# A change to a kernel

A Trainium2 kernel in Tile. Each change is traced through the code before it is run; then its result is given, and at the end why.

## The inputs

From the reference program:

~~~python
kernel_name = 'mk_xattn_seq_d4_seqx_r4_b829f0'
~~~

The reference program's inputs, by name, type and shape:

~~~text
x: float32 [8, 100, 512]
ctx_2048: float32 [8, 361, 512]
mask_Bx1xSxS2_ff0: float32 [8, 1, 100, 361]
L0_xattn_Wq: float32 [512, 512]
L0_xattn_bq: float32 [512]
L0_xattn_Wk: float32 [512, 128]
L0_xattn_bk: float32 [128]
L0_xattn_Wv: float32 [512, 128]
L0_xattn_bv: float32 [128]
L0_xattn_Wo: float32 [512, 512]
L0_xattn_bo: float32 [512]
L0_xattn_gamma: float32 [512]
L0_xattn_beta: float32 [512]
L1_xattn_ln1_w: float32 [512]
L1_xattn_ln1_b: float32 [512]
L1_xattn_ln2_w: float32 [512]
L1_xattn_ln2_b: float32 [512]
L1_xattn_maa_x: float32 [512]
L1_xattn_maa_w: float32 [512]
L1_xattn_maa_k: float32 [512]
L1_xattn_maa_v: float32 [512]
L1_xattn_maa_r: float32 [512]
L1_xattn_maa_g: float32 [512]
L1_xattn_maa_w1: float32 [512, 160]
L1_xattn_maa_w2: float32 [5, 32, 512]
L1_xattn_time_decay: float32 [512]
L1_xattn_decay_w1: float32 [512, 64]
L1_xattn_decay_w2: float32 [64, 512]
L1_xattn_faaaa: float32 [32, 16, 1]
L1_xattn_Wr: float32 [512, 512]
L1_xattn_Wk: float32 [512, 512]
L1_xattn_Wv: float32 [512, 512]
L1_xattn_Wg: float32 [512, 512]
L1_xattn_Wo: float32 [512, 512]
L1_xattn_gn_w: float32 [512]
L1_xattn_gn_b: float32 [512]
L1_xattn_fmaa_k: float32 [512]
L1_xattn_fmaa_r: float32 [512]
L1_xattn_fWk: float32 [512, 512]
L1_xattn_fWr: float32 [512, 512]
L1_xattn_fWv: float32 [512, 512]
L2_xattn_w_q: float32 [512, 512]
L2_xattn_w_k: float32 [512, 512]
L2_xattn_w_v: float32 [512, 512]
L2_xattn_w_o: float32 [512, 512]
L2_xattn_alpha: float32 []
L3_xattn_ln1_scale: float32 [512]
L3_xattn_ln1_offset: float32 [512]
L3_xattn_wq1: float32 [512, 2048]
L3_xattn_bq1: float32 [2048]
L3_xattn_wk1: float32 [512, 2048]
L3_xattn_bk1: float32 [2048]
L3_xattn_wv1: float32 [512, 2048]
L3_xattn_bv1: float32 [2048]
L3_xattn_wo1: float32 [2048, 512]
L3_xattn_bo1: float32 [512]
L3_xattn_bias_k1: float32 [1, 1, 16, 128]
L3_xattn_bias_v1: float32 [1, 1, 16, 128]
L3_xattn_ln2_scale: float32 [512]
L3_xattn_ln2_offset: float32 [512]
L3_xattn_wq2: float32 [512, 2048]
L3_xattn_bq2: float32 [2048]
L3_xattn_wk2: float32 [512, 2048]
L3_xattn_bk2: float32 [2048]
L3_xattn_wv2: float32 [512, 2048]
L3_xattn_bv2: float32 [2048]
L3_xattn_wo2: float32 [2048, 512]
L3_xattn_bo2: float32 [512]
L3_xattn_bias_k2: float32 [1, 1, 16, 128]
L3_xattn_bias_v2: float32 [1, 1, 16, 128]
L3_xattn_ln_mlp_scale: float32 [512]
L3_xattn_ln_mlp_offset: float32 [512]
L3_xattn_w_fc1: float32 [512, 2048]
L3_xattn_b_fc1: float32 [2048]
L3_xattn_w_fc2: float32 [2048, 512]
L3_xattn_b_fc2: float32 [512]
~~~

## The kernel

This version passes the check below. Parts that the changes do not touch are left out, as marked.

~~~python
from contextlib import ExitStack
import numpy as np
import concourse.bass as bass
import concourse.tile as tile
from concourse import mybir
from concourse._compat import with_exitstack
from concourse.masks import make_identity
F32 = mybir.dt.float32
AF = mybir.ActivationFunctionType
ALU = mybir.AluOpType
AX = mybir.AxisListType
PSUM = bass.MemoryType.PSUM
P = 128
B, L, C, S = 8, 100, 512, 361
T = B * L
NC = C // P
HB = B // 2
HT = HB * L
BLK = ((0, 128), (128, 128), (256, S - 256))
KB = 121
FLT_MAX = 3.4028234663852886e38
PV = [
# ... lines 23 to 33 left out
PV_AT, PV_N = {}, 0
# ... lines 35 to 37 left out
RV = [
# ... lines 39 to 41 left out
RV_AT, RV_N = {}, 0
# ... lines 43 to 46 left out
def kernel_body(ctx: ExitStack, tc: tile.TileContext, d: dict, out: bass.AP):
    nc = tc.nc
    const = ctx.enter_context(tc.tile_pool(name="const", bufs=1))
    xpool = ctx.enter_context(tc.tile_pool(name="xres", bufs=1))
    ident = const.tile([P, P], F32, tag="ident", name="ident")
    make_identity(nc, ident)
    pv = const.tile([P, PV_N], F32, tag="pv", name="pv")
    nc.sync.dma_start(out=pv, in_=d["pvec"])
    eps6 = const.tile([P, 1], F32, tag="eps6", name="eps6")
    nc.vector.memset(eps6, 1e-6)
    eps5 = const.tile([P, 1], F32, tag="eps5", name="eps5")
    nc.vector.memset(eps5, 1e-5)
    alpha = const.tile([P, 1], F32, tag="alpha", name="alpha")
    mv = const.tile([L, B, 2], F32, tag="mv", name="mv")
    rstd = const.tile([L, B], F32, tag="rstd", name="rstd")
    def col(name, c):
        at = PV_AT[name] + c
        return pv[:, at : at + 1]
    def row_bcast(dst, name, parts, lo=0, n=None):
        at, size = RV_AT[name]
        n = size if n is None else n
        nc.sync.dma_start(out=dst, in_=d["rvec"][0:1, at + lo : at + lo + n].to_broadcast([parts, n]))
    row_bcast(alpha, "L2_xattn_alpha", P)
    x = [xpool.tile([L, C], F32, tag=f"x{b}", name=f"x{b}") for b in range(B)]
    def load(pool, name, k, n, tag, lo=None):
        t = pool.tile([P, k, n], F32, tag=tag, name=tag)
        src = d[name] if lo is None else d[name][:, lo : lo + n]
        nc.sync.dma_start(out=t, in_=src.rearrange("(c p) n -> p c n", p=P))
        return t
    def mm_sum(dst, pairs):
        for i, (lt, r) in enumerate(pairs):
            nc.tensor.matmul(dst, lhsT=lt, rhs=r, start=(i == 0), stop=(i == len(pairs) - 1))
    def stats(pool, b, into=None):
        st = pool.tile([L, 6], F32, tag="bnst", name="bnst")
        nc.vector.bn_stats(st, x[b])
        nc.vector.bn_aggr((mv if into is None else into)[:, b, :], st)
    def finish_stats(eps):
        nc.scalar.activation(rstd, mv[:, :, 1], AF.Sqrt, bias=eps[:L], scale=1.0)
        nc.vector.reciprocal(rstd, rstd)
    def normalized(dst, b):
        nc.vector.tensor_scalar(
            dst, x[b], mv[:, b, 0:1], rstd[:, b : b + 1], ALU.subtract, ALU.mult
        )
    def layer_norm_half(dst, h, pool, psum, tag, scale, offset, bufs=2):
# ... lines 91 to 96 left out
        for i, b in enumerate(bs):
            t = pool.tile([L, C], F32, tag="xhat", name="xhat", bufs=bufs)
            normalized(t, b)
            pt = psum.tile([P, 512], F32, tag=tag, name="pt")
# ... lines 101 to 107 left out
    NH = 16
    prep = ctx.enter_context(tc.tile_pool(name="prep", bufs=1))
    def new_hT():
        return prep.tile([P, NC, HT], F32, tag="hT", name="hT")
    def prepare(layer, tmp, into):
        wx = prep.tile([P, NC, NH], F32, tag=f"wx{layer}", name="wx")
        hv = tmp.tile([NH, 3, P], F32, tag="hv", name="hv", bufs=1)
# ... lines 115 to 118 left out
        dkd = folded.tile([NH, P], F32, tag=f"dk{layer}", name="dkd")
        nc.sync.dma_start(out=dkd, in_=dk)
        nc.vector.tensor_tensor(hv[:, 1], dk, hv[:, 2], ALU.mult)
        ch = prep.tile([NH, 1], F32, tag=f"ch{layer}", name="ch")
        nc.vector.tensor_reduce(ch, hv[:, 1], AX.X, ALU.add)
        dv = prep.tile([P, NH], F32, tag=f"dv{layer}", name="dv")
        at, bt = PV_AT[f"L3_xattn_bias_v{layer}"], PV_AT[f"L3_xattn_bv{layer}"]
# ... lines 126 to 128 left out
        for h in range(NH + 2):
            if h < NH:
                wq = tmp.tile([P, NC, P], F32, tag="wqx", name="wqx", bufs=3)
                nc.sync.dma_start(out=wq, in_=d[f"L3_xattn_wq{layer}"][h])
                kb = tmp.tile([P, P], F32, tag="kb", name="kb", bufs=3)
# ... lines 134 to 146 left out
    folded = ctx.enter_context(tc.tile_pool(name="folded", bufs=1, space=bass.MemoryType.DRAM))
    carry = wctx.enter_context(tc.tile_pool(name="carry", bufs=1))
    mv1 = const.tile([L, B, 2], F32, tag="mv1", name="mv1")
    rstd1 = const.tile([L, B], F32, tag="rstd1", name="rstd1")
    groups = ((0, 1, 2, 3), (4, 5, 6), (7,))
    wpool = wctx.enter_context(tc.tile_pool(name="w", bufs=4))
    rows0, factors, UB = [], [], 2
    def fold_chunk(c, left, right, dst, pf, pool):
        mm_sum(pf, [(left[:, i, c * P : (c + 1) * P], right[:, i, :]) for i in range(NC)])
        t = pool.tile([P, C], F32, tag="rr", name="fo", bufs=1)
        nc.scalar.copy(t, pf)
        nc.sync.dma_start(out=dst[:, c, :], in_=t)
    wqk_d = folded.tile([P, NC, C], F32, tag="wqk", name="wqk_d")
    wvo_d = folded.tile([P, NC, C], F32, tag="wvo", name="wvo_d")
    with ExitStack() as es:
        p1 = es.enter_context(tc.tile_pool(name="l0_1", bufs=1))
        p2 = es.enter_context(tc.tile_pool(name="l0_2", bufs=2))
        p4 = es.enter_context(tc.tile_pool(name="l0_4", bufs=4))
        ps = es.enter_context(tc.tile_pool(name="l0_ps", bufs=2, space=PSUM))
        NPAIR, PROWS, QR = 4, 800, 115
        row_tiles = [(r, min(QR, PROWS - r)) for r in range(0, PROWS, QR)]
        HV = 17
        keys3 = (0, KB, S - KB)
        wk = load(p1, "L0_xattn_Wk", NC, P, "wk")
        qmask = p1.tile([P, 2], F32, tag="qmask", name="qmask")
        nc.sync.dma_start(out=qmask, in_=d["qmask"])
        kT = p1.tile([P, B, S], F32, tag="kT", name="kT")
        v = p1.tile([KB, B, 3, 8 * HV + 16], F32, tag="v", name="v")
        nc.gpsimd.memset(v, 1.0)
        qb = p1.tile([P, 4, 2], F32, tag="qb", name="qb")
# ... lines 177 to 179 left out
        wv = bv = wq = wo = xT = bo = gamma = beta = None
        turn0 = [0]
        def evict0(o, i):
            turn0[0] += 1
            if turn0[0] % 2:
                nc.scalar.copy(o, i)
            else:
                nc.vector.tensor_copy(o, i)
        def keys_values(b):
            cx = p2.tile([P, NC, S], F32, tag="cx", name="cx")
            nc.sync.dma_start(
                out=cx, in_=d["ctxT"][:, b * S : (b + 1) * S].rearrange("(c p) s -> p c s", p=P)
            )
            nonlocal wv, bv, wq, wo, xT, bo, gamma, beta
            if b == 0:
                wq = load(wpool, "L0_xattn_Wq", NC, C, "w")
                xT = p1.tile([P, NC, T], F32, tag="xT", name="xT")
                nc.sync.dma_start(out=xT, in_=d["xT"].rearrange("(c p) t -> p c t", p=P))
                wv = load(p1, "L0_xattn_Wv", NC, P, "wv")
                bv = p1.tile([P, P], F32, tag="bv", name="bv")
                row_bcast(bv, "L0_xattn_bv", P)
            if b == 1:
                for i in range(B):
                    nc.sync.dma_start(out=x[i], in_=d["x"][i])
                wo = load(wpool, "L0_xattn_Wo", NC, C, "w")
                bo = p1.tile([L, C], F32, tag="bo", name="bo")
                row_bcast(bo, "L0_xattn_bo", L)
                gamma = p1.tile([L, C], F32, tag="gamma", name="gamma")
                row_bcast(gamma, "L0_xattn_gamma", L)
                beta = p1.tile([L, C], F32, tag="beta", name="beta")
                row_bcast(beta, "L0_xattn_beta", L)
            if b == 2:
                factors.extend(load(wpool, f"L2_xattn_w_{j}", NC, C, "w") for j in "qk")
            pk = ps.tile([P, 512], F32, tag="av", name="pk")
            mm_sum(pk[:, :S], [(wk[:, c, :], cx[:, c, :]) for c in range(NC)])
            nc.scalar.activation(kT[:, b, :], pk[:, :S], AF.Identity, bias=col("L0_xattn_bk", 0), scale=1.0)
            yield
            pw = ps.tile([P, 512], F32, tag="av", name="pw")
            for k, lo in enumerate(keys3):
                mm_sum(pw[:KB, k * P : (k + 1) * P], [(cx[:, c, lo : lo + KB], wv[:, c, :]) for c in range(NC)])
            for k in range(3):
                nc.vector.tensor_tensor(
                    v[:, b, k, : 8 * HV].rearrange("p (h e) -> p h e", e=HV)[:, :, :16],
                    pw[:KB, k * P : (k + 1) * P].rearrange("p (h e) -> p h e", e=16),
                    bv[:KB].rearrange("p (h e) -> p h e", e=16),
                    ALU.add,
                )
            nc.gpsimd.memset(v[: 3 * KB - S, b, 2, :], 0.0)
        def queries(b, qz):
            for g in range(4):
                if g == 2:
                    yield
                pq = ps.tile([P, 512], F32, tag="av", name="pq")
                mm_sum(
                    pq[:, : 2 * L],
                    [(wq[:, c, g * P : (g + 1) * P], xT[:, c, b * L : (b + 2) * L]) for c in range(NC)],
                )
                src = pq[:, : 2 * L].rearrange("p (b l) -> p b l", l=L)
                nc.scalar.activation(
                    qz[:, :, 0, g, :], src, AF.Identity, bias=qb[:, g, 0:1], scale=qmask[:, 0:1]
                )
                nc.vector.tensor_scalar(
                    qz[:, :, 1, g, :], src, qmask[:, 1:2], qb[:, g, 1:2], ALU.mult, ALU.add
                )
        def masks(b):
            tiles = []
            for r0, n in row_tiles:
                mk = p2.tile([QR, S], F32, tag="mask", name="mask", bufs=6)
                tiles.append(mk)
                done, lo = 0, r0 % L
                while done < n:
                    m = min(n - done, L - lo)
                    nc.sync.dma_start(
                        out=mk[done : done + m], in_=d["mask_Bx1xSxS2_ff0"][b, 0, lo : lo + m]
                    )
                    done, lo = done + m, 0
            return tiles
        def scores(b, t, qz):
            r0, n = row_tiles[t]
            banks = []
            for p in range(NPAIR):
                ch = slice(32 * p, 32 * p + 32)
                sc = ps.tile([P, 512], F32, tag="sc", name="sc", bufs=4)
# ... lines 263 to 269 left out
        def softmaxed(t, sc, mk):
            n = row_tiles[t][1]
            pr = p4.tile([QR, S], F32, tag="pr", name="pr", bufs=6)
            nm = p4.tile([QR, 1], F32, tag="nm", name="nm", bufs=6)
            nc.vector.tensor_tensor_reduce(
                out=pr[:n], in0=sc[:n, :S], in1=mk[t][:n], scale=-1.0, scalar=FLT_MAX,
                op0=ALU.add, op1=ALU.min, accum_out=nm[:n],
            )
            nc.scalar.activation(pr[:n], pr[:n], AF.Exp, bias=nm[:n], scale=-1.0)
            return pr
        def turned(t, p, pr, at):
            r0, n = row_tiles[t]
            pt = ps.tile([P, 512], F32, tag="tp", name="pt")
            for k, lo in enumerate(keys3):
                nc.tensor.transpose(pt[:KB, k * n : (k + 1) * n], pr[:n, lo : lo + KB], ident[:n, :n])
            def copied():
                turn0[0] = p
                evict0(at[:, :, r0 : r0 + n], pt[:KB, : 3 * n].rearrange("p (k r) -> p k r", r=n))
            return copied
        def finish(bs):
            cols = slice(bs[0], bs[-1] + 1)
            nc.scalar.activation(rstd[:, cols], mv[:, cols, 1], AF.Sqrt, bias=eps6[:L], scale=1.0)
            nc.vector.reciprocal(rstd[:, cols], rstd[:, cols])
            for b in bs:
                yield
                nc.vector.scalar_tensor_tensor(x[b], x[b], mv[:, b, 0:1], gamma, ALU.subtract, ALU.mult)
                nc.vector.scalar_tensor_tensor(x[b], x[b], rstd[:, b : b + 1], beta, ALU.mult, ALU.add)
                stats(p2, b, mv1)
            nc.scalar.activation(rstd1[:, cols], mv1[:, cols, 1], AF.Sqrt, bias=eps5[:L], scale=1.0)
            nc.vector.reciprocal(rstd1[:, cols], rstd1[:, cols])
        def values(b, par, ats, y):
            av = ps.tile([P, 512], F32, tag="av", name="av")
            for k in range(3):
                for p in range(NPAIR):
                    lo = (2 * p + par) * HV
                    nc.tensor.matmul(
                        av[32 * p : 32 * p + 32, :HT], lhsT=v[:, b, k, lo : lo + 32],
                        rhs=ats[p][:, k, par * HT : (par + 1) * HT], start=(k == 0), stop=(k == 2),
                    )
            ac = p2.tile([P, HT], F32, tag="ac", name="ac", bufs=1)
            evict0(ac, av[:, :HT])
            yield
            pt = ps.tile([P, 512], F32, tag="av", name="pty")
            for g in range(4):
                nc.tensor.transpose(pt[:L, g * P : (g + 1) * P], ac[:, g * L : (g + 1) * L], ident)
            parts = pt[:L].rearrange("l (g p e) -> l g p e", g=4, e=32)
            rs = p2.tile([L, 4, NPAIR], F32, tag="rs", name="rs")
            nc.vector.reciprocal(rs, parts[:, :, :, 16])
            out4 = y.rearrange("l (p a g e) -> l a g p e", a=2, g=4, e=16)[:, par]
            nc.vector.tensor_tensor(
                out4, parts[:, :, :, :16], rs.unsqueeze(3).to_broadcast([L, 4, NPAIR, 16]), ALU.mult
            )
            if par == 0:
                return
            yield
            pt = ps.tile([P, 512], F32, tag="av", name="pty")
            for c in range(NC):
                nc.tensor.transpose(pt[:, c * L : (c + 1) * L], y[:, c * P : (c + 1) * P], ident[:L, :L])
            yT = p2.tile([P, NC, L], F32, tag="yT", name="yT", bufs=1)
            nc.scalar.copy(yT.rearrange("p c l -> p (c l)"), pt[:, :HT])
            yield
            po = ps.tile([P, 512], F32, tag="av", name="po")
            mm_sum(po[:L, :], [(yT[:, c, :], wo[:, c, :]) for c in range(NC)])
            nc.gpsimd.tensor_tensor(x[b], x[b], bo, ALU.add)
            nc.vector.tensor_tensor(x[b], po[:L, :], x[b], ALU.add)
            stats(p2, b)
            for bs in groups:
                if b == bs[-1]:
                    yield from finish(bs)
        steps, qzs = [], {}
        def advance():
            for g in list(steps):
                try:
                    next(g)
                except StopIteration:
                    steps.remove(g)
        def added_keys():
            for layer in (1, 2):
                yield from prepare(layer, p2, added)
        adding = added_keys()
        def first_rows():
            nb = carry.tile([L, UB], F32, tag="nb0", name="nb0")
            nc.vector.scalar_tensor_tensor(nb, mv1[:, :UB, 0], -1.0, rstd1[:, :UB], ALU.mult, ALU.mult)
            for b in range(UB):
                t = carry.tile([L, C], F32, tag="xhat", name="xhat", bufs=2)
                nc.scalar.activation(t, x[b], AF.Identity, scale=rstd1[:, b : b + 1], bias=nb[:, b : b + 1])
                rows0.append(t)
        def start(gen):
            steps.append(gen)
        def whole(gen):
            for _ in gen:
                pass
        def new_queries(b):
            qzs[b] = p2.tile([P, 2, 2, 4, L], F32, tag="qz", name="qz")
            return queries(b, qzs[b])
        ordered = {mybir.EngineType.PE, mybir.EngineType.DVE, mybir.EngineType.Activation}
        with tc.manual_schedule(engines=ordered):
            whole(keys_values(0))
            whole(new_queries(0))
            before = None
            for b in range(B):
                mk = masks(b)
                ats = [p2.tile([KB, 3, PROWS], F32, tag="at", name="at", bufs=4) for _ in range(NPAIR)]
                y = p2.tile([L, C], F32, tag="y", name="y", bufs=1)
                for t in range(len(row_tiles)):
                    banks = scores(b, t, qzs[b - b % 2])
                    if t == 1 and b > 0:
                        last = values(b - 1, 1, *late)
                        next(last)
                        start(last)
                    copies = []
                    if before is not None:
                        copies = [turned(before[0], p, before[1][p], before[2][p]) for p in range(2)]
                        copies[0]()
                    prs = [softmaxed(t, banks[p], mk) for p in range(NPAIR)]
                    for copied in copies[1:]:
                        copied()
# ... lines 387 to 389 left out
                    if before is not None:
                        for p in range(2, NPAIR):
                            turned(before[0], p, before[1][p], before[2][p])()
                    before = (t, prs, ats)
                    if b == B - 1 and t == 4:
                        first_rows()
                    if t == 1 and b + 1 < B:
                        start(keys_values(b + 1))
                    if t == 4:
                        start(values(b, 0, ats, y))
                    if t == 5 and b % 2 == 0 and b + 2 < B:
                        start(new_queries(b + 2))
                late = (ats, y)
            for p in range(NPAIR):
                if p == 0:
                    fold_chunk(0, *factors, wqk_d, ps.tile([P, 512], F32, tag="av", name="pf"), p2)
# ... lines 406 to 410 left out
    UT, L1 = UB * L, L + 1
    L1_ORDERED = {mybir.EngineType.PE}
    with ExitStack() as es:
        p1 = es.enter_context(tc.tile_pool(name="l1_1", bufs=1))
        pb = es.enter_context(tc.tile_pool(name="l1_2", bufs=2))
        ps = es.enter_context(tc.tile_pool(name="l1_ps", bufs=2, space=PSUM))
        early = ExitStack()
        pp1 = early.enter_context(tc.tile_pool(name="l1_3", bufs=1))
        rep = es.enter_context(tc.tile_pool(name="l1_rep", bufs=2, space=bass.MemoryType.DRAM))
        def const_tile(name, shape, src=None, pool=p1):
            t = pool.tile(shape, F32, tag=name, name=name)
            nc.sync.dma_start(out=t, in_=d[name] if src is None else src)
            return t
# ... lines 424 to 437 left out
        def bank(name="pm", tag="m", bufs=3):
            return ps.tile([P, 512], F32, tag=tag, name=name, bufs=bufs)
        def two(t):
            return t[:, : 2 * UT].rearrange("p (c t) -> p c t", c=2)
        def wide(name, bufs=5):
            return pp1.tile([P, NC, UT], F32, tag="mix", name=name, bufs=bufs)
        def split(t):
            return t.rearrange("p c (b l) -> p c b l", l=L)
        def normed(u, means, rs, scale, offset, out):
            if not out:
                out.append(pb.tile([P, NC, UT], F32, tag="xu", name="xu", bufs=3))
            xu = out[0]
            pair = [bank("pn") for _ in range(2)]
            us = slice(u * UB, (u + 1) * UB)
            nb = pb.tile([L, UB], F32, tag="nb", name="nb")
            nc.vector.scalar_tensor_tensor(nb, means[:, us, 0], -1.0, rs[:, us], ALU.mult, ALU.mult)
            for i in range(UB):
                b = u * UB + i
                if rows0:
                    t = rows0.pop(0)
                else:
                    t = carry.tile([L, C], F32, tag="xhat", name="xhat", bufs=2)
                    nc.scalar.activation(t, x[b], AF.Identity, scale=rs[:, b : b + 1], bias=nb[:, i : i + 1])
                for c in range(NC):
                    at = (c % 2) * UT + i * L
                    nc.tensor.transpose(pair[c // 2][:, at : at + L], t[:, c * P : (c + 1) * P], ident[:L, :L])
            for c in range(NC):
                nc.scalar.activation(
                    xu[:, c], two(pair[c // 2])[:, c % 2], AF.Identity, scale=col(scale, c), bias=col(offset, c)
                )
            yield
        def shifted(u, xu, which):
            sx = pb.tile([P, NC, UT], F32, tag="sx", name="sx")
            s4, d4 = split(xu), split(sx)
            nc.gpsimd.tensor_tensor(d4[:, :, :, 1:L], s4[:, :, :, 0 : L - 1], s4[:, :, :, 1:L], ALU.subtract)
            nc.gpsimd.tensor_tensor(
                d4[:, :, :, 0], first[:, which, :, u * UB : (u + 1) * UB], s4[:, :, :, 0], ALU.subtract
            )
            return sx
        def mixed_by(m, sx, xu, name):
            for c in range(NC):
                nc.vector.scalar_tensor_tensor(m[:, c], sx[:, c], col(name, c), xu[:, c], ALU.mult, ALU.add)
        def through(w, m, evict_to):
            for h in range(2):
                pp = bank("pp")
                for i in range(2):
                    c = 2 * h + i
                    mm_sum(two(pp)[:, i], [(w[:, k, c * P : (c + 1) * P], m[:, k]) for k in range(NC)])
                evict_to(slice(2 * h, 2 * h + 2), two(pp))
                yield
        def prescan(u, out):
            got = []
            yield from normed(u, mv1, rstd1, "L1_xattn_ln1_w", "L1_xattn_ln1_b", got)
            xu = got[0]
            sx = shifted(u, xu, 1)
            yield
            m = wide("mix")
# ... lines 495 to 500 left out
            ta = pp1.tile([P, UT], F32, tag="ta", name="ta", bufs=1)
            tb = pp1.tile([64, UT], F32, tag="tb", name="tb", bufs=1)[:32]
# ... lines 503 to 541 left out
            wT = pb.tile([P, NC, UB, L1], F32, tag="w", name="wT")
# ... lines 543 to 546 left out
            dt = pp1.tile([64, UT], F32, tag="tb", name="dt", bufs=1)
# ... lines 548 to 550 left out
            for which, lead in (("v", 0.0), ("k", 1.0)):
                t = pb.tile([P, NC, UB, L1], F32, tag=which, name=which)
# ... lines 553 to 557 left out
                if which == "v":
                    vd = rep.tile([NC, 8, 4, 4, UB * L1], F32, tag="vd", name="vd")
# ... lines 560 to 566 left out
            r = pb.tile([P, NC, UT], F32, tag="r", name="r")
# ... lines 568 to 585 left out
            g = pb.tile([P, NC, UT], F32, tag="g", name="g", bufs=2)
            out["g"] = g
            yield from through(wts["g"], mg, lambda cs, pp: nc.scalar.activation(g[:, cs], pp, AF.Silu))
        def decays(u, c):
            wd = pb.tile([P, 4, UB * L1], F32, tag="wd", name="wd", bufs=1)
            nc.scalar.copy(
                wd, ready[u]["w"][:, c].rearrange("p b l -> p (b l)").unsqueeze(1).to_broadcast([P, 4, UB * L1])
            )
            return wd
        def spread_values(u, c, i):
            va = pb.tile([P, 4, UB, L1], F32, tag="va", name="va", bufs=3)
            nc.sync.dma_start(
                out=va.rearrange("p q b l -> p (q b l)"),
                in_=ready[u]["vd"][c, :, i].rearrange("h q t -> h (q t)").unsqueeze(1).to_broadcast([8, 16, 4 * UB * L1]),
            )
            return va
        def to_psum(u, c, i, va):
            a = ps.tile([P, 2, 512], F32, tag="a", name="a")
            a = a.rearrange("p k n -> p (k n)")[:, : 4 * UB * L1]
            nc.scalar.copy(a, va.rearrange("p q b l -> p (q b l)"))
            nc.scalar.copy(a.rearrange("p (q l) -> p q l", l=L1)[:, :, 0], s0[:, c, u, i])
            return a
        def states(u, c, i, a, wd):
# ... lines 609 to 612 left out
            st = pb.tile([P, 4, UB, L1], F32, tag="st", name="st", bufs=3)
# ... lines 614 to 621 left out
        def gather_heads(i, st, py):
            for q in range(4):
                nc.tensor.matmul(
                    py[32 * q : 32 * q + 32].rearrange("p (b l) -> p b l", l=L), lhsT=gather[:, i], rhs=st[:, q], start=(i == 0), stop=(i == 3)
                )
        def own_token(u, c):
            k, r, v, y = (ready[u][j] for j in "krvy")
            pu = bank("pu")
            for i in range(2):
                ruk = pb.tile([P, UT], F32, tag="ruk", name="ruk")
# ... lines 632 to 639 left out
        def head_norms(u, c, py):
# ... lines 641 to 648 left out
            sq = pb.tile([P, 2, UT], F32, tag="sq", name="sq", bufs=1)
# ... lines 650 to 657 left out
        def after(u):
# ... lines 659 to 682 left out
            nc.scalar.activation(rstd[:, cols], mv[:, cols, 1], AF.Sqrt, bias=eps5[:L], scale=1.0)
            nc.vector.reciprocal(rstd[:, cols], rstd[:, cols])
            yield
            got = []
            yield from normed(u, mv, rstd, "L1_xattn_ln2_w", "L1_xattn_ln2_b", got)
            xu = got[0]
            sx = shifted(u, xu, 0)
            yield
            xk, xr, kk = y, sx, xu
# ... lines 692 to 696 left out
            for i, b in enumerate(bs):
# ... lines 698 to 700 left out
                rr = pb.tile([P, C], F32, tag="rr", name="rr", bufs=1)[:L]
# ... lines 702 to 709 left out
        def mixing(u, pool, wqk, wvo, tags):
            bs = range(u * UB, (u + 1) * UB)
            xT, qk = (pb.tile([P, NC * UB * n], F32, tag=tag, name=tag) for tag, n in tags)
            xT, qk = (t[:, : NC * UT].rearrange("p (c t) -> p c t", c=NC) for t in (xT, qk))
            loaded = []
            for b in bs:
                cx = pool.tile([P, NC, S], F32, tag="cx", name="cx")
# ... lines 717 to 719 left out
                cr = pool.tile([P, 3, C], F32, tag="cr", name="cr")
# ... lines 721 to 736 left out
            for i, b in enumerate(bs):
                sc = bank("sc")
                mm_sum(sc[:L, :S], [(qk[:, c, i * L : (i + 1) * L], loaded[i][0][:, c, :]) for c in range(NC)])
                nm = pool.tile([L, 1], F32, tag="nm", name="nm")
                nc.vector.tensor_reduce(nm, sc[:L, :S], AX.X, ALU.max, negate=True)
                pr = pool.tile([L, S], F32, tag="pr", name="pr")
                ss = pool.tile([L, 1], F32, tag="ss", name="ss")
# ... lines 744 to 748 left out
            for i, b in enumerate(bs):
# ... lines 750 to 754 left out
                at = pool.tile([P, 3, L], F32, tag="probT", name="probT")
# ... lines 756 to 776 left out
        NU, STEPS = B // UB, 4 * NC
        ready = [{} for _ in range(NU)]
        running = []
        def begin(gen, rate=1.0):
            running.append([gen, rate, 0.0])
        def advance():
            for item in list(running):
                item[2] += item[1]
                while item[2] > 0.99:
                    item[2] -= 1.0
                    try:
                        next(item[0])
                    except StopIteration:
                        running.remove(item)
                        break
        def last_norm(u):
            for b in range(u * UB, (u + 1) * UB):
                stats(pb, b)
            cols = slice(u * UB, (u + 1) * UB)
            nc.scalar.activation(rstd[:, cols], mv[:, cols, 1], AF.Sqrt, bias=eps5[:L], scale=1.0)
            nc.vector.reciprocal(rstd[:, cols], rstd[:, cols])
            yield
            dst = third[3][:, :, u * UT : (u + 1) * UT]
            yield from normed(u, mv, rstd, "L3_xattn_ln1_scale", "L3_xattn_ln1_offset", [dst])
        def first_unit():
            yield from mixing(0, *third[:3], (("r", L), ("w", L1)))
            yield from last_norm(0)
        def following(u):
            yield
            yield
            yield
            yield from after(u)
            if u > 0:
                yield from mixing(u, *third[:3], (("r", L), ("w", L1)) if u % 2 == 0 else (("v", L1), ("k", L1)))
            if u == 1:
                yield from last_norm(1)
        third = []
        with tc.manual_schedule(engines=L1_ORDERED):
# ... lines 815 to 824 left out
            for n in range(NU * STEPS + 1):
                u, c, i = n // STEPS, n % STEPS // 4, n % 4
                if u < NU:
                    if n % STEPS == 0:
                        ready[u]["y"] = pb.tile([P, NC, UT], F32, tag="y", name="y")
                        ready[u]["sd"] = pb.tile([P, UT], F32, tag="sd", name="sd", bufs=1)
                    if n in (9, 11, 13, 15):
                        fold_chunk((n - 9) // 2, *others, wvo_d, bank("pf"), pb)
                    if n == 15:
                        wfr = load(p1, "L1_xattn_fWr", NC, C, "wfr")
                        wfv = load(p1, "L1_xattn_fWv", NC, C, "wfv")
                    if n % STEPS == STEPS // 2 and u + 2 < NU:
                        begin(preparing[u + 1])
# ... lines 838 to 849 left out
                if late is not None:
                    lu, lc, li, lst = late
                    if lc % 2 == 0 and li == 0:
                        py = ps.tile([P, 512], F32, tag="py", name="py", bufs=1)
# ... lines 854 to 859 left out
                if n == 3 * STEPS - 3:
                    assert not any(item[0] in preparing for item in running)
                    early.close()
                    third.append(es.enter_context(tc.tile_pool(name="l2", bufs=2)))
                    for src in (wqk_d, wvo_d):
                        t = wpool.tile([P, NC, C], F32, tag="w", name="w")
# ... lines 866 to 873 left out
    ROWS = NH * L
    TR = 124
    tiles_of_rows = [(r, min(TR, ROWS - r)) for r in range(0, ROWS, TR)]
    NT = len(tiles_of_rows)
    blocks = (range(0, 3), range(3, 6), range(6, 9), range(9, 13))
    qscale = 1.0 / float(np.sqrt(np.float32(P)))
    with ExitStack() as es:
        big = es.enter_context(tc.tile_pool(name="l3_big", bufs=1))
        p2 = es.enter_context(tc.tile_pool(name="l3_2", bufs=2))
        p4 = es.enter_context(tc.tile_pool(name="l3_4", bufs=3))
        one = es.enter_context(tc.tile_pool(name="l3_1", bufs=1))
        pw = es.enter_context(tc.tile_pool(name="l3_w", bufs=4))
        ps = es.enter_context(tc.tile_pool(name="l3_ps", bufs=2, space=PSUM))
        dram = es.enter_context(tc.tile_pool(name="l3_dram", bufs=2, space=bass.MemoryType.DRAM))
        qz = big.tile([P, HB, NC, ROWS], F32, tag="qz", name="qz")
        probs = [big.tile([P, 3 * KB], F32, tag=f"pr{i}", name=f"pr{i}") for i in range(3)]
# ... lines 890 to 892 left out
        def evict(o, i):
            turn[0] += 1
            if turn[0] % 2:
                nc.scalar.copy(o, i)
            else:
                nc.vector.tensor_copy(o, i)
        def head_tile(name, layer, h, tag, shape):
            t = pw.tile(shape, F32, tag=tag, name=tag)
            nc.sync.dma_start(out=t, in_=d[f"L3_xattn_{name}{layer}"][h])
            return t
        def added_scores(hT, er, wx, ch):
            pe = ps.tile([P, 512], F32, tag="sc", name="pe")
            mm_sum(pe[:NH, :HT], [(wx[:, c, :], hT[:, c, :]) for c in range(NC)])
            eT = p2.tile([NH, HT], F32, tag="q", name="eT", bufs=3)
            nc.vector.tensor_scalar(eT, pe[:NH, :HT], ch, qscale, ALU.add, ALU.mult)
            ed = dram.tile([HB, ROWS], F32, tag="ed", name="ed")
# ... lines 909 to 915 left out
            pt = ps.tile([P, 512], F32, tag="sc", name="pt")
            nc.tensor.transpose(pt[:TR, : NT * HB], er, ident[: NT * HB, : NT * HB])
            ep = p2.tile([TR, NT * HB], F32, tag="ep", name="ep", bufs=1)
            nc.vector.tensor_copy(ep, pt[:TR, : NT * HB])
            return ep
        def project_queries(layer, hT, added):
            ep, ahead = None, None
            er = p2.tile([NT * HB, TR], F32, tag="er", name="er", bufs=1)
            nc.gpsimd.memset(er, 0.0)
            def through_keys(h, q, wk):
                for c in range(NC):
                    pk = ps.tile([P, 512], F32, tag=("mm", "sc")[c % 2], name="pk", bufs=2)
                    nc.tensor.matmul(pk[:, :HT], lhsT=wk[:, c * P : (c + 1) * P], rhs=q, start=True, stop=True)
                    evict(qz[:, :, c, h * L : (h + 1) * L], pk[:, :HT].rearrange("p (b l) -> p b l", l=L))
            for h in range(NH):
                wq = head_tile("wq", layer, h, "wa", [P, NC, P])
                wk = head_tile("wk", layer, h, "wb", [P, C])
                pq = ps.tile([P, 512], F32, tag="z", name="pq", bufs=2)
                mm_sum(pq[:, :HT], [(wq[:, c, :], hT[:, c, :]) for c in range(NC)])
                q = p2.tile([P, HT], F32, tag="q", name="q", bufs=3)
# ... lines 936 to 945 left out
        def attend(b, i, ep, pd):
            cT = p2.tile([P, NC, S], F32, tag="cT", name="cT")
            nc.sync.dma_start(out=cT, in_=d["ctxTb"][b])
            cr = p2.tile([KB, 3, C], F32, tag="cr", name="cr")
            nc.sync.dma_start(out=cr, in_=d["ctxR"][b])
            for block in blocks:
                r0 = tiles_of_rows[block[0]][0]
                n = sum(tiles_of_rows[t][1] for t in block)
                at = p2.tile([KB, 3, 484], F32, tag="at", name="at")
                for t in block:
                    lo, r = tiles_of_rows[t]
                    sc = ps.tile([P, 512], F32, tag="sc", name="sc")
# ... lines 958 to 960 left out
                    nm = p4.tile([P, 1], F32, tag="nm", name="nm")
                    nc.vector.tensor_reduce(nm[:r], sc[:r, : S + 1], AX.X, ALU.max, negate=True)
                    pr = probs[(i * NT + t) % 3]
                    ss = p4.tile([P, 1], F32, tag="ss", name="ss")
# ... lines 965 to 969 left out
                    pt = ps.tile([P, 512], F32, tag="tp", name="pt")
# ... lines 971 to 978 left out
                for c in range(NC):
                    pz = ps.tile([P, 512], F32, tag="z", name="pz")
# ... lines 981 to 988 left out
        def project_outputs(layer, half, pd, dv):
            oT = big.tile([P, NC, HT], F32, tag="oT", name="oT")
            heads, wos = [], []
            for h in range(NH):
                wv = head_tile("wv", layer, h, "wa", [P, NC, P])
                wos.append(head_tile("wo", layer, h, "wb", [P, C]))
                u = p2.tile([P, HB, L], F32, tag="u", name="u")
# ... lines 996 to 1001 left out
                pa = ps.tile([P, 512], F32, tag="mm", name="pa", bufs=2)
                mm_sum(pa[:, :HT], [(wv[:, c, :], qz[:, :, c, h * L : (h + 1) * L]) for c in range(NC)])
                aT = p2.tile([P, HT], F32, tag="aT", name="aT", bufs=3)
                nc.vector.tensor_tensor(aT, pa[:, :HT], u.rearrange("p b l -> p (b l)"), ALU.add)
                heads.append(aT)
                if h % 2 == 1:
                    for c in range(NC):
                        po = ps.tile([P, 512], F32, tag="mm", name="po", bufs=2)
# ... lines 1010 to 1019 left out
            for i in range(HB):
                b = half * HB + i
                pt = ps.tile([P, 512], F32, tag="tp", name="pt")
# ... lines 1023 to 1025 left out
        def normalize(layer, half):
            hT = new_hT()
            layer_norm_half(hT, half, p2, ps, "tp", f"L3_xattn_ln{layer}_scale", f"L3_xattn_ln{layer}_offset")
            return hT
        steps = [(layer, half) for layer in (1, 2) for half in range(2)]
        hT = third[3]
        for n, (layer, half) in enumerate(steps):
            wx, ch, dv = added[layer]
            ep = project_queries(layer, hT, (wx, ch))
            pd = dram.tile([HB, ROWS], F32, tag="pd", name="pd")
# ... lines 1036 to 1039 left out
    FF = 2048
    with ExitStack() as es:
        p1 = es.enter_context(tc.tile_pool(name="mlp_1", bufs=1))
        p2 = es.enter_context(tc.tile_pool(name="mlp_2", bufs=2))
        p4 = es.enter_context(tc.tile_pool(name="mlp_4", bufs=4))
        ps = es.enter_context(tc.tile_pool(name="mlp_ps", bufs=2, space=PSUM))
        w1 = [load(p1, "L3_xattn_w_fc1", NC, C, f"fc1_{i}", lo=i * C) for i in range(FF // C)]
        w2 = p1.tile([P, FF // P, C], F32, tag="fc2", name="fc2")
        nc.sync.dma_start(out=w2, in_=d["L3_xattn_w_fc2"].rearrange("(c p) n -> p c n", p=P))
        halves = [hT, p1.tile([P, NC, HT], F32, tag="hT1", name="hT1")]
        for h in range(2):
# ... lines 1051 to 1055 left out
            gT = p2.tile([P, FF // P, HT], F32, tag="gT", name="gT")
            for f in range(FF // P):
                i, lo = f // NC, (f % NC) * P
                pp = ps.tile([P, 512], F32, tag="a", name="pp", bufs=4)
                mm_sum(pp[:, :HT], [(w1[i][:, c, lo : lo + P], halves[h][:, c, :]) for c in range(NC)])
                nc.scalar.activation(gT[:, f, :], pp[:, :HT], AF.Gelu, bias=col("L3_xattn_b_fc1", f), scale=1.0)
            for c in range(NC):
                cs = slice(c * P, (c + 1) * P)
                po = ps.tile([P, 512], F32, tag="b", name="po")
                mm_sum(po[:, :HT], [(w2[:, f, cs], gT[:, f, :]) for f in range(FF // P)])
                oT = p2.tile([P, HT], F32, tag="oT", name="oT")
                nc.scalar.activation(oT, po[:, :HT], AF.Identity, bias=col("L3_xattn_b_fc2", c), scale=1.0)
                pt = ps.tile([P, 512], F32, tag="t", name="pt")
# ... lines 1069 to 1085 left out
    def by_group(w):
        return w.reshape(-1, 8, 4, 16).transpose(0, 2, 1, 3).reshape(-1, C)
# ... lines 1088 to 1094 left out
        rows = [a[f"L3_xattn_{n}{i}"].reshape(16, P) for n in ("bias_k", "bk", "bq")]
# ... lines 1096 to 1104 left out
    def by_key(w):
        return w.reshape(-1, NC, 8, 16).transpose(0, 1, 3, 2).reshape(-1, C)
# ... lines 1107 to 1135 left out
def kernel(**inputs):
# ... lines 1137 to 1140 left out
    for name, arr in _layouts(inputs).items():
        arrays[f"in_{name}"] = arr
        aps[name] = nc.dram_tensor(f"in_{name}", arr.shape, mybir.dt.from_np(arr.dtype), kind="ExternalInput").ap()
    out = nc.dram_tensor("out_0", (B, L, C), F32, kind="ExternalOutput").ap()
# ... lines 1145 to 1149 left out
~~~

## The check

Each version is built for the chip and then run in the instruction-level simulator with its race detector on. The run must end, and the outputs must be finite and agree with the reference within bounds. A version can fail by a data race, a semaphore race, a deadlock, NaN or inf, wrong values, a read of memory that it has not written, or a refusal by the build. The simulator fills memory that was never written with NaN and refuses most reads of bytes that still belong to an earlier tile. Tile gives a tile its slot at its first write; tiles of one tag take their slots in the order in which the code first writes them, while other ready work may be reordered; a deadlock over slots is found when the kernel is built. The race detector takes semaphore waits and drains, with what follows from them, as order. Queue order serves between TensorE's matmuls and transposes, except in the row-tile case below; on another engine it does not order a compute instruction's write after an earlier compute instruction's read, whatever the distance. It also counts as data races, when nothing orders them, two engines on one PSUM bank and 32-partition quadrant, reads included; two matmuls from different row tiles of one tiling mode into one bank and quadrant; and two Pool instructions in which different Q7 cores both read or both write the same 16 partitions, the cores being counted from each operand's start partition. A wait on an engine's compute instruction covers its earlier compute instructions. Most reads of SBUF or PSUM bytes last written under another tensor's name are refused, padding included.

## Change 1, to the kernel above

~~~diff
--- before.py
+++ after.py
@@ -185,20 +185,23 @@
                 nc.scalar.copy(o, i)
             else:
                 nc.vector.tensor_copy(o, i)
-        def keys_values(b):
+        contexts = {}
+        def keys(b):
             cx = p2.tile([P, NC, S], F32, tag="cx", name="cx")
             nc.sync.dma_start(
                 out=cx, in_=d["ctxT"][:, b * S : (b + 1) * S].rearrange("(c p) s -> p c s", p=P)
             )
+            contexts[b] = cx
             nonlocal wv, bv, wq, wo, xT, bo, gamma, beta
             if b == 0:
                 wq = load(wpool, "L0_xattn_Wq", NC, C, "w")
                 xT = p1.tile([P, NC, T], F32, tag="xT", name="xT")
-                nc.sync.dma_start(out=xT, in_=d["xT"].rearrange("(c p) t -> p c t", p=P))
-                wv = load(p1, "L0_xattn_Wv", NC, P, "wv")
-                bv = p1.tile([P, P], F32, tag="bv", name="bv")
-                row_bcast(bv, "L0_xattn_bv", P)
+                rows = d["xT"].rearrange("(c p) t -> p c t", p=P)
+                nc.sync.dma_start(out=xT[:, :, : 2 * L], in_=rows[:, :, : 2 * L])
             if b == 1:
+                nc.sync.dma_start(
+                    out=xT[:, :, 2 * L :], in_=d["xT"].rearrange("(c p) t -> p c t", p=P)[:, :, 2 * L :]
+                )
                 for i in range(B):
                     nc.sync.dma_start(out=x[i], in_=d["x"][i])
                 wo = load(wpool, "L0_xattn_Wo", NC, C, "w")
@@ -213,7 +216,13 @@
             pk = ps.tile([P, 512], F32, tag="av", name="pk")
             mm_sum(pk[:, :S], [(wk[:, c, :], cx[:, c, :]) for c in range(NC)])
             nc.scalar.activation(kT[:, b, :], pk[:, :S], AF.Identity, bias=col("L0_xattn_bk", 0), scale=1.0)
-            yield
+        def key_values(b):
+            cx = contexts.pop(b)
+            nonlocal wv, bv
+            if b == 0:
+                wv = load(p1, "L0_xattn_Wv", NC, P, "wv")
+                bv = p1.tile([P, P], F32, tag="bv", name="bv")
+                row_bcast(bv, "L0_xattn_bv", P)
             pw = ps.tile([P, 512], F32, tag="av", name="pw")
             for k, lo in enumerate(keys3):
                 mm_sum(pw[:KB, k * P : (k + 1) * P], [(cx[:, c, lo : lo + KB], wv[:, c, :]) for c in range(NC)])
@@ -225,22 +234,18 @@
                     ALU.add,
                 )
             nc.gpsimd.memset(v[: 3 * KB - S, b, 2, :], 0.0)
-        def queries(b, qz):
-            for g in range(4):
-                if g == 2:
-                    yield
-                pq = ps.tile([P, 512], F32, tag="av", name="pq")
-                mm_sum(
-                    pq[:, : 2 * L],
-                    [(wq[:, c, g * P : (g + 1) * P], xT[:, c, b * L : (b + 2) * L]) for c in range(NC)],
-                )
-                src = pq[:, : 2 * L].rearrange("p (b l) -> p b l", l=L)
-                nc.scalar.activation(
-                    qz[:, :, 0, g, :], src, AF.Identity, bias=qb[:, g, 0:1], scale=qmask[:, 0:1]
-                )
-                nc.vector.tensor_scalar(
-                    qz[:, :, 1, g, :], src, qmask[:, 1:2], qb[:, g, 1:2], ALU.mult, ALU.add
-                )
+        def queries(b, g):
+            if g == 0:
+                qzs[b] = p2.tile([P, 2, 2, 4, L], F32, tag="qz", name="qz")
+            qz = qzs[b]
+            pq = ps.tile([P, 512], F32, tag="av", name="pq")
+            mm_sum(
+                pq[:, : 2 * L],
+                [(wq[:, c, g * P : (g + 1) * P], xT[:, c, b * L : (b + 2) * L]) for c in range(NC)],
+            )
+            src = pq[:, : 2 * L].rearrange("p (b l) -> p b l", l=L)
+            nc.scalar.activation(qz[:, :, 0, g, :], src, AF.Identity, bias=qb[:, g, 0:1], scale=qmask[:, 0:1])
+            nc.vector.tensor_scalar(qz[:, :, 1, g, :], src, qmask[:, 1:2], qb[:, g, 1:2], ALU.mult, ALU.add)
         def masks(b):
             tiles = []
             for r0, n in row_tiles:
@@ -283,7 +288,7 @@
             for k, lo in enumerate(keys3):
                 nc.tensor.transpose(pt[:KB, k * n : (k + 1) * n], pr[:n, lo : lo + KB], ident[:n, :n])
             def copied():
-                turn0[0] = p
+                turn0[0] = p // 3
                 evict0(at[:, :, r0 : r0 + n], pt[:KB, : 3 * n].rearrange("p (k r) -> p k r", r=n))
             return copied
         def finish(bs):
@@ -351,21 +356,16 @@
             nb = carry.tile([L, UB], F32, tag="nb0", name="nb0")
             nc.vector.scalar_tensor_tensor(nb, mv1[:, :UB, 0], -1.0, rstd1[:, :UB], ALU.mult, ALU.mult)
             for b in range(UB):
-                t = carry.tile([L, C], F32, tag="xhat", name="xhat", bufs=2)
+                t = carry.tile([L, C], F32, tag=f"xhat{b}", name="xhat")
                 nc.scalar.activation(t, x[b], AF.Identity, scale=rstd1[:, b : b + 1], bias=nb[:, b : b + 1])
                 rows0.append(t)
         def start(gen):
             steps.append(gen)
-        def whole(gen):
-            for _ in gen:
-                pass
-        def new_queries(b):
-            qzs[b] = p2.tile([P, 2, 2, 4, L], F32, tag="qz", name="qz")
-            return queries(b, qzs[b])
         ordered = {mybir.EngineType.PE, mybir.EngineType.DVE, mybir.EngineType.Activation}
         with tc.manual_schedule(engines=ordered):
-            whole(keys_values(0))
-            whole(new_queries(0))
+            keys(0)
+            for g in range(4):
+                queries(0, g)
             before = None
             for b in range(B):
                 mk = masks(b)
@@ -380,25 +380,26 @@
                     copies = []
                     if before is not None:
                         copies = [turned(before[0], p, before[1][p], before[2][p]) for p in range(2)]
-                        copies[0]()
+                        for copied in copies:
+                            copied()
                     prs = [softmaxed(t, banks[p], mk) for p in range(NPAIR)]
-                    for copied in copies[1:]:
-                        copied()
                     if b > 0:
                         next(adding, None)
                     advance()
+                    if t == 0:
+                        key_values(b)
+                    if t == 4 and b + 1 < B:
+                        keys(b + 1)
+                    if t in (2, 6) and b - b % 2 + 2 < B:
+                        queries(b - b % 2 + 2, b % 2 * 2 + t // 6)
                     if before is not None:
                         for p in range(2, NPAIR):
                             turned(before[0], p, before[1][p], before[2][p])()
                     before = (t, prs, ats)
                     if b == B - 1 and t == 4:
                         first_rows()
-                    if t == 1 and b + 1 < B:
-                        start(keys_values(b + 1))
                     if t == 4:
                         start(values(b, 0, ats, y))
-                    if t == 5 and b % 2 == 0 and b + 2 < B:
-                        start(new_queries(b + 2))
                 late = (ats, y)
             for p in range(NPAIR):
                 if p == 0:
@@ -443,28 +444,29 @@
             return pp1.tile([P, NC, UT], F32, tag="mix", name=name, bufs=bufs)
         def split(t):
             return t.rearrange("p c (b l) -> p c b l", l=L)
-        def normed(u, means, rs, scale, offset, out):
-            if not out:
-                out.append(pb.tile([P, NC, UT], F32, tag="xu", name="xu", bufs=3))
-            xu = out[0]
-            pair = [bank("pn") for _ in range(2)]
+        def normed(u, means, rs, scale, offset, out, tag, ahead=True):
             us = slice(u * UB, (u + 1) * UB)
-            nb = pb.tile([L, UB], F32, tag="nb", name="nb")
+            nb = pb.tile([L, UB], F32, tag=f"nb{tag}", name="nb", bufs=1)
             nc.vector.scalar_tensor_tensor(nb, means[:, us, 0], -1.0, rs[:, us], ALU.mult, ALU.mult)
             for i in range(UB):
                 b = u * UB + i
                 if rows0:
                     t = rows0.pop(0)
                 else:
-                    t = carry.tile([L, C], F32, tag="xhat", name="xhat", bufs=2)
+                    t = carry.tile([L, C], F32, tag=tag, name="xhat", bufs=1)
                     nc.scalar.activation(t, x[b], AF.Identity, scale=rs[:, b : b + 1], bias=nb[:, i : i + 1])
+                    if ahead:
+                        yield
+                if not out:
+                    out.append(pb.tile([P, NC, UT], F32, tag="xu", name="xu", bufs=3))
+                pn = bank("pn")
                 for c in range(NC):
-                    at = (c % 2) * UT + i * L
-                    nc.tensor.transpose(pair[c // 2][:, at : at + L], t[:, c * P : (c + 1) * P], ident[:L, :L])
-            for c in range(NC):
-                nc.scalar.activation(
-                    xu[:, c], two(pair[c // 2])[:, c % 2], AF.Identity, scale=col(scale, c), bias=col(offset, c)
-                )
+                    nc.tensor.transpose(pn[:, c * L : (c + 1) * L], t[:, c * P : (c + 1) * P], ident[:L, :L])
+                for c in range(NC):
+                    nc.scalar.activation(
+                        out[0][:, c, i * L : (i + 1) * L], pn[:, c * L : (c + 1) * L], AF.Identity,
+                        scale=col(scale, c), bias=col(offset, c),
+                    )
             yield
         def shifted(u, xu, which):
             sx = pb.tile([P, NC, UT], F32, tag="sx", name="sx")
@@ -487,7 +489,7 @@
                 yield
         def prescan(u, out):
             got = []
-            yield from normed(u, mv1, rstd1, "L1_xattn_ln1_w", "L1_xattn_ln1_b", got)
+            yield from normed(u, mv1, rstd1, "L1_xattn_ln1_w", "L1_xattn_ln1_b", got, "xhat1")
             xu = got[0]
             sx = shifted(u, xu, 1)
             yield
@@ -684,7 +686,7 @@
             nc.vector.reciprocal(rstd[:, cols], rstd[:, cols])
             yield
             got = []
-            yield from normed(u, mv, rstd, "L1_xattn_ln2_w", "L1_xattn_ln2_b", got)
+            yield from normed(u, mv, rstd, "L1_xattn_ln2_w", "L1_xattn_ln2_b", got, "xhat0")
             xu = got[0]
             sx = shifted(u, xu, 0)
             yield
@@ -797,7 +799,7 @@
             nc.vector.reciprocal(rstd[:, cols], rstd[:, cols])
             yield
             dst = third[3][:, :, u * UT : (u + 1) * UT]
-            yield from normed(u, mv, rstd, "L3_xattn_ln1_scale", "L3_xattn_ln1_offset", [dst])
+            yield from normed(u, mv, rstd, "L3_xattn_ln1_scale", "L3_xattn_ln1_offset", [dst], "xhat1", False)
         def first_unit():
             yield from mixing(0, *third[:3], (("r", L), ("w", L1)))
             yield from last_norm(0)
@@ -834,7 +836,7 @@
                         wfr = load(p1, "L1_xattn_fWr", NC, C, "wfr")
                         wfv = load(p1, "L1_xattn_fWv", NC, C, "wfv")
                     if n % STEPS == STEPS // 2 and u + 2 < NU:
-                        begin(preparing[u + 1])
+                        begin(preparing[u + 1], 1.1)
                     if i == 0:
                         wd = decays(u, c)
                     if n + 2 < NU * STEPS:
~~~

### Trace

1. Hunks in the diff's order.
 - (a) `keys_values` becomes `keys(b)`, with `contexts[b] = cx`. Tags "cx" (p2, 2 slots) and "xT" (p1). The `xT` load is cut into columns `: 2 * L` at b == 0 and `2 * L :` at b == 1.
 - (b) `key_values(b)` takes `pw`, `wv`, `bv` and the writes to `v`.
 - (c) `queries(b, g)` does one group per call and makes the "qz" tile at g == 0.
 - (d) `turn0[0] = p // 3` changes which engine evicts the transposed probabilities.
 - (e) `first_rows` uses carry tags xhat0 and xhat1, one slot each.
 - (f) `whole` and `new_queries` go; the prologue calls `keys(0)` and `queries(0, 0..3)`.
 - (g) In the loop both early copies precede `softmaxed`. `key_values`, `keys` and `queries` are called at t == 0, t == 4 and t in (2, 6).
 - (h) `normed` takes a tag and `ahead`, uses one PSUM bank per batch row, and yields after the activation. Three callers change.
 - (i) `begin(preparing[u + 1], 1.1)`.

2. Loop extent. `row_tiles` steps 0, 115, 230, 345, 460, 575, 690 below 800, so t runs 0 to 6 and every trigger is reached. The last row tile has 110 rows.

3. Context tiles. `keys(0)` writes cx slot 0 and `key_values(0)` pops it at b=0, t=0. `keys(1)` at b=0, t=4 takes the other slot, and `key_values(1)` reads it at b=1, t=0. `keys(2)` comes at b=1, t=4, when cx(0) has had its last reader. At most two are live. The last trip, `key_values(7)` at b=7, t=0, pops what `keys(7)` stored at b=6, t=4. This closes.

4. Are `kT` and `v` written before use? `scores(b, 0)` is left out, but it runs after `keys(b)` in every trip: in the prologue for 0, at t=4 of the previous trip otherwise. `v[:, b]` is written at t=0, while `values(b, 0, ...)` is started at t=4 and `values(b, 1, ...)` in the next trip. `wv` and `bv` are loaded inside `key_values(0)` before `mm_sum` reads them. Both closures declare them nonlocal. Ordered correctly.

5. Query schedule by hand. The guard is `t in (2, 6) and b - b % 2 + 2 < B`, the call is `queries(b - b % 2 + 2, b % 2 * 2 + t // 6)`.
 - b=0: t=2 gives queries(2, 0); t=6 gives queries(2, 1).
 - b=1: t=2 gives queries(2, 2); t=6 gives queries(2, 3).
 - b=4, a middle trip: queries(6, 0) and (6, 1). b=5: (6, 2) and (6, 3).
 - b=6 and 7: 8 < 8 is false, so none.
 All four groups of a pair exist before `scores(2, 0, qzs[2])`. The "qz" tag has two slots, for the current pair and the next. The group arithmetic is right.

6. What do those calls read from `xT`? The operand is `xT[:, c, b * L : (b + 2) * L]`. In the prologue that is columns 0 to 199, which the b == 0 DMA `out=xT[:, :, : 2 * L]` writes. For queries(2, 0) it is columns 200 to 399. The question is whether the second DMA, `out=xT[:, :, 2 * L :]`, has been issued by then.

7. That DMA stands under `if b == 1:` in `keys`. The call `keys(1)` comes from `if t == 4 and b + 1 < B: keys(b + 1)` with b = 0, so at t=4. The call `queries(2, 0)` comes at b=0, t=2, two row tiles earlier in the traced code. Only `keys(0)` has run before it, and it wrote columns 0 to 199. `xT` is a bufs=1 tile made once in `keys(0)`, and no other printed line writes it. Its initial value is `None`, so the few omitted setup lines before that declaration cannot have filled it.

8. Could the tracker place the DMA first? The read is traced before the write, so the dependency drawn is a write after a read: the DMA waits for the matmuls. PE is in `ordered` as well. The four matmuls of queries(2, 0) therefore take 128 x 200 moving columns per chunk from bytes nobody has written, on every schedule. Those bytes hold the NaN fill; a matmul carries it into `pq`, and both evictions into `qz[:, :, 0, 0, :]` and `qz[:, :, 1, 0, :]`. queries(2, 1) at t=6 comes after `keys(1)` and reads real data. The fault is confined to group 0 of batches 2 and 3, and is certain.

9. Does anything stop the build sooner? The tile was already given its slot by the first DMA, so the read is of a live tile, in bounds, with legal shapes. `pq[:, :200]` and the two query evictions keep their old operand forms. `contexts` is a plain dict. Nothing visible here refuses the version.

10. Eviction hunk. `turn0[0] = p // 3` is 0 for p = 0 to 2, so the increment gives 1 and ScalarE copies; for p = 3 it gives 2 and VectorE copies. Both may read PSUM. Tag "tp" has two slots: the two tiles for p = 0 and 1 are transposed and then copied before `softmaxed`, and p = 2 and 3 follow in turn. Sound.

11. `normed`. Each `pn` holds 4 x 100 = 400 fp32 columns in one 2 KiB bank; the transposes only overwrite, and the evictions follow them. Could two generators hold the same one-slot xhat tag across a yield? `prescan` uses xhat1 and `after` uses xhat0. `last_norm` uses xhat1 with `ahead` False, and needs `third`, filled only after the assertion that no `preparing` item is running. That pair is kept apart. Overlap between `after` generators rests partly on unseen lines. With `rows0` filled, the first two rows use tags xhat0 and xhat1, written at b=7, t=4 and popped in order.

12. The rate 1.1 makes preparation finish no later in steps than 1.0, so the assertion at `n == 3 * STEPS - 3` is not made harder by the rate; the added yields cost two steps per unit. The Python-side count depends on lines left out and is not settled here.

13. Weighing. The certain fault is at b=0, t=2: `queries(2, 0)` reads `xT` columns 200 to 399 before `keys(1)` loads them at t=4. The NaN fill is its consequence; the cause and first event is the read of unwritten memory. The forecast is a failure by that read, with NaN as the nearest other label and the unsettled generator timing well behind.

Verdict before the run: it reads memory that it has not written, or goes out of bounds (chance of passing: 3 in 100).

### Result

The version read memory that it had not written, or went out of bounds.

~~~text
RuntimeError: Attempt to read data for sbuf tensor xT_127 (id: 30) accessed memory that's uninitialized
~~~

## Trying a fix

Step 7 found this fault. The message's `xT_127` (id 30) is the `xT` tile: `queries(2, 0)` at b=0, t=2 reads columns 200 to 399, which only `keys(1)` at t=4 loads. The load must be issued after the prologue but before t=2, and `key_values(0)` at t=0 is such a place.

~~~diff
--- before.py
+++ after.py
@@ -200,7 +200,4 @@
                 nc.sync.dma_start(out=xT[:, :, : 2 * L], in_=rows[:, :, : 2 * L])
             if b == 1:
-                nc.sync.dma_start(
-                    out=xT[:, :, 2 * L :], in_=d["xT"].rearrange("(c p) t -> p c t", p=P)[:, :, 2 * L :]
-                )
                 for i in range(B):
                     nc.sync.dma_start(out=x[i], in_=d["x"][i])
@@ -224,4 +221,7 @@
                 bv = p1.tile([P, P], F32, tag="bv", name="bv")
                 row_bcast(bv, "L0_xattn_bv", P)
+                nc.sync.dma_start(
+                    out=xT[:, :, 2 * L :], in_=d["xT"].rearrange("(c p) t -> p c t", p=P)[:, :, 2 * L :]
+                )
             pw = ps.tile([P, 512], F32, tag="av", name="pw")
             for k, lo in enumerate(keys3):
~~~

`key_values(0)` runs at b=0, t=0, after the prologue's queries and before `queries(2, 0)`, so the matmuls now wait for columns 200 to 799. The `xT` tile keeps its slot and no space is added. The open risk is what the first fault hid: whatever the simulator would have met after this read. Chance of passing: 82 in 100.

The patched version passed the check.

The pass confirms that the moved load closes the fault and that the risks in the forecast, which rested on left-out lines, raised no failure; the version was not run on a chip. The patch cures and keeps the split, giving up only the load's later place at t=4. "must be issued after the prologue" is false as a need: `keys(0)` could issue it too, and "after" only keeps it deferred.

## Why change 1 failed

The rule that decides the case, that a matmul's read needs an earlier write of those bytes, comes from the check. The dependency follows code order, so a load traced after the read cannot serve it. Before the change, `keys_values(0)` loaded all of `xT` in the prologue. A chip would be harmed too (not run): by the code, group 0 of the queries for batches 2 and 3 would be computed from leftover SBUF bytes.

The trace in hindsight. The forecast was right, and by the right cause. Step 7 decided it, on the columns of step 6. Step 12 is false where it says "the added yields cost two steps per unit": that yield stands in the `else` of `if rows0:`, so unit 0, whose two rows come from `rows0`, gains none in `prescan`. Step 8's NaN reaching `pq` was not run, since the simulator stopped at the read. The doubts in steps 11 and 12 rested on left-out lines. The patched version leaves those hunks as they were and passed the check with them.

To carry over. When one load is split into pieces issued at different points of the code, list each reader's column range with the point where it is traced, and check that every piece the range touches is issued earlier in code order.
